# A change to a kernel

A Trainium2 kernel in raw Bass. Each change is traced through the code before it is run; then its result is given, and at the end why.

## The inputs

From the reference program:

~~~python
kernel_name = 'mk_gnn_preln_d4_gnn_r8_87c4cf'
~~~

The reference program's inputs, by name, type and shape:

~~~text
x: float32 [6250, 128]
src: int32 [206250]
dst: int32 [206250]
edge_attr_128: float32 [206250, 128]
edge_attr_2: float32 [206250, 2]
edge_weight: float32 [206250]
L1_gnn_mW1: float32 [258, 128]
L1_gnn_mb1: float32 [128]
L1_gnn_mW2: float32 [128, 128]
L1_gnn_mb2: float32 [128]
L1_gnn_uW1: float32 [256, 128]
L1_gnn_ub1: float32 [128]
L1_gnn_uW2: float32 [128, 128]
L1_gnn_ub2: float32 [128]
L1_gnn_gamma: float32 [128]
L1_gnn_beta: float32 [128]
L2_gnn_weight: float32 [128, 128]
L2_gnn_bias: float32 [128]
L3_gnn_W1: float32 [3, 128, 128]
L3_gnn_b1: float32 [3, 128]
L3_gnn_g1: float32 [3, 128]
L3_gnn_be1: float32 [3, 128]
L3_gnn_W2: float32 [3, 128, 128]
L3_gnn_b2: float32 [3, 128]
L3_gnn_g2: float32 [3, 128]
L3_gnn_be2: float32 [3, 128]
~~~

## The kernel

This version passes the check below. Parts that the changes do not touch are left out, as marked.

~~~python
from contextlib import ExitStack
import concourse.bass as bass
from concourse import mybir
FP32 = mybir.dt.float32
I32 = mybir.dt.int32
ALU = mybir.AluOpType
ACT = mybir.ActivationFunctionType
ENG = mybir.EngineType
NODES = 6250
EDGES = 206250
F = 128
P = 128
BLOCKS = -(-NODES // P)
# ... lines 14 to 17 left out
TROWS = SG * P
STEPS = TROWS
U = 16
QUAD = 4
QUADS = U // QUAD
AHEAD = 2 * QUAD
BODIES = STEPS // U
SLOTS = 8
PARTS = 3
# ... lines 27 to 30 left out
LAYERS = 3
CHUNK = 4
CHUNKS = BLOCKS // CHUNK
C1 = CHUNKS + 1
WN = 2
WCOLS = WN * BLOCKS
# ... lines 37 to 42 left out
WSLOT = 2 * P
# ... lines 44 to 46 left out
HSLOTS = 3
WPAD = 4 * -(-WCOLS // 4)
BF16 = mybir.dt.bfloat16
NP = BLOCKS * P
# ... lines 51 to 57 left out
QN = STEPS // QUAD
# ... lines 59 to 62 left out
EARLY_CHUNKS = 11
# ... lines 64 to 66 left out
EWN = 6
def group_schedule():
# ... lines 69 to 76 left out
    at += [STEPS + v for v in range(len(groups) - k)]
    return groups, at
GROUPS_OF, GROUP_STEP = group_schedule()
GROUP_AT = {step: k for k, step in enumerate(GROUP_STEP)}
EXTRA = sum(step >= STEPS for step in GROUP_STEP)
LAST_SRC = EARLY_CHUNKS * CHUNK
# ... lines 83 to 88 stand in the diff
    if m < QN:
        return list(range(m * QUAD, (m + 1) * QUAD))
    return [step for step in (STEPS + (m - QN) * 2, STEPS + (m - QN) * 2 + 1) if step < STEPS + EXTRA]
WINDOW_LOADS = {}
for _k, _step in enumerate(GROUP_STEP):
    _n = position_of(GROUP_STEP[_k - EWN]) + 4 if _k >= EWN else position_of(_step) - 4
    WINDOW_LOADS.setdefault(_n, []).append(_k)
def uses(*names):
    table, n = {}, 0
    for pos in range(POSITIONS):
        for name in names:
            b = BLOCK_DONE.get(pos - LAG[name])
            if b is not None:
# ... lines 102 to 107 left out
assert WCH * WGC == WG and BODIES * U == STEPS and CHUNKS * CHUNK + 1 == BLOCKS and CHUNKS % 2 == 0 and TROWS >= TILES
def build_gnn(nc, x, rec, dst_rows, ends, sup_ends, attr128, attr2, mW1, mb1, mW2, mb2, uW1, ub1, uW2, ub2, gamma, beta,
              W2g, bias2g, L3W1T, L3b1, L3g1, L3be1, L3W2T, L3b2, L3g2, L3be2, out):
    ctx = ExitStack()
    with ctx:
# ... lines 113 to 117 left out
        weight_mat = nc.dram_tensor("weight_mat", (BLOCKS, P, NP), FP32).ap()
        count_mat = nc.dram_tensor("count_mat", (BLOCKS, P, NP), BF16).ap()
# ... lines 120 to 124 left out
        x_tab = nc.dram_tensor("x_tab", (NP, F), FP32).ap()
        tables = [nc.dram_tensor(f"table{k}", (NODES, F), FP32).ap() for k in range(2)]
        X = sb("X", [P, BLOCKS, F])
        H = sb("H", [P, BLOCKS, F])
        ACC = sb("ACC", [P, BLOCKS, 2 * F + 1])
        T1 = sb("T1", [P, BLOCKS, F])
        BIG = sb("BIG", [P, 2 * NP])
# ... lines 132 to 150 left out
        REL_WT = sb("REL_WT", [P, 2 * TROWS])
# ... lines 152 to 164 left out
        LOF = BIG[:, 0:WG * P].rearrange("p (g j c) -> p g j c", j=WN, c=HALF)
        CODEF = BIG[:, WG * P:2 * WG * P].rearrange("p (g j c) -> p g j c", j=WN, c=HALF)
        WF = T1f[:, NP - WG * P:NP].rearrange("p (g j c) -> p g j c", j=WN, c=HALF)
# ... lines 168 to 174 left out
        OA = OA_.bitcast(BF16).rearrange("p (s w c) -> p s w c", s=HSLOTS, w=HW)
        OH = [flat.bitcast(BF16).rearrange("p (k w c) -> p k w c", k=1 + PARTS, w=HW) for flat in (OH0_, OH1_, WT[:, 0:HOT])]
        WST = WST_.bitcast(BF16).rearrange("p (a k w j) -> p a k w j", a=2, k=2 + PARTS, w=WPB)
# ... lines 178 to 181 left out
        PT = BIG[:, 2 * NP - SG * PARTS * P:2 * NP].bitcast(BF16).rearrange("p (g k e) -> p g k e", k=2 * PARTS, e=P)
# ... lines 183 to 185 left out
        def of_parts(flat):
            return flat[:, 0:3 * NP // 2].bitcast(BF16).rearrange("p (b k f) -> p b k f", k=3, f=F)
        HP = [of_parts(BIG), of_parts(ACCf)]
        CIN = [REL_WT[:, 0:NP // 2].bitcast(BF16), BIG[:, 3 * NP // 2:2 * NP].bitcast(BF16), ACCf[:, 3 * NP // 2:2 * NP].bitcast(BF16)]
# ... lines 190 to 195 left out
        FW = [BIG[:, w * 2 * FSRC * P:(w + 1) * 2 * FSRC * P] for w in range(FW_FIRST)]
        FW += [BIG[:, 3 * NP // 2 + w * 2 * FSRC * P:3 * NP // 2 + (w + 1) * 2 * FSRC * P] for w in range(2)]
        FW += [NODE[:, 0:2 * FSRC, :].rearrange("p k f -> p (k f)")]
# ... lines 199 to 210 left out
        mW1s = sb("mW1s", [P, 2 * F])
        wc = sb("wc", [P, F])
# ... lines 213 to 215 left out
        mW2s = sb("mW2s", [P, F])
        uW1s = sb("uW1s", [P, 2, F])
        uW2s = sb("uW2s", [P, F])
        Wgs = sb("Wgs", [P, F])
        lw1 = sb("lw1", [P, F])
        lw2 = sb("lw2", [P, F])
        bc = {}
# ... lines 223 to 230 stand in the diff
        be1c = sb("be1c", [P, LAYERS])
        w2i = early(WG, I32)
        wnode = early(WN * WG).rearrange("p (j g) -> p j g", g=WG)
        tw = early(WG)
# ... lines 235 to 264 left out
        RS = BIG[:, 2 * NP - SG * 3 * P:2 * NP].rearrange("p (g c r) -> p g c r", c=P, r=3)
        RELF = BIG[:, 0:SG * P].rearrange("p (g c) -> p g c", c=P)
        SRCF = BIG[:, SG * P:2 * SG * P].rearrange("p (g c) -> p g c", c=P)
        cmp = T2[:, 2 * SG * P:2 * SG * P + SG * (BLOCKS - 1)].rearrange("p (g b) -> p g b", b=BLOCKS - 1)
        PP = [ctx.enter_context(nc.psum_tensor(f"ps{k}", [P, 1024], FP32)) for k in range(4)]
        PS = [PP[k // 2][:, k % 2 * 512:(k % 2 + 1) * 512] for k in range(8)]
        waits_passed = sem("waits_passed")
        consts, ident_zero = sem("consts"), sem("ident_zero")
        x_in, weights_in, layer_in = sem("x_in"), sem("weights_in"), sem("layer_weights_in")
# ... lines 274 to 279 left out
        staged, slots_free = sem("indices_staged"), sem("slots_free")
        sum_ready, acc_ready = sem("step_sum_ready"), sem("acc_initialised")
# ... lines 282 to 292 left out
        p_ps, p_sb, q_sb = sem("pq_in_psum"), sem("p_in_sbuf"), sem("q_in_sbuf")
# ... lines 294 to 316 left out
        cblk_in = [sem(f"count_block_in{k}") for k in range(3)]
        wsum_ps, wsum_used, csum_ps, osum_ready = sem("dense_sum_ready"), sem("dense_sum_used"), sem("count_sum_ready"), sem("out_sum_ready")
# ... lines 319 to 321 left out
        parts_ready = sem("h_parts_ready")
        general_sum, general_slots, general_hot, general_staged, general_init = (
            sem("general_sum_ready"), sem("general_slots_free"), sem("general_onehot_ready"), sem("general_indices_staged"), sem("general_pad"))
        x_stored_in, fin_ps, fin_free, FIN0, STORED = regs_in, wsum_ps, wsum_used, BLOCKS + 2, 128 + 16
        general_out = sem("general_table_stored")
        general_gathered = [sem(f"general_gathered{k}") for k in range(SLOTS)]
        rows_added = sem("gathered_rows_added")
        t_std, xr_used = sem("t_std_ready"), sem("x_row_used")
        xn_aggr, xn_std, xn_norm, newh = sem("new_x_mean_var_ready"), sem("new_x_std_ready"), sem("new_x_scale_ready"), sem("new_h_ready")
        counts_ready, node_step, t_aggr = general_sum, general_hot, general_staged
# ... lines 332 to 338 stand in the diff
        def chunks(eng, body):
            with eng.Fori(0, CHUNKS // 2) as i:
                body(i * 2, CHUNK, 0)
# ... lines 342 to 358 left out
        def due(n, name, body):
            b = BLOCK_DONE.get(n - LAG[name])
            if b is not None:
# ... lines 362 to 379 left out
        def blk(array, c, nb):
            return array[:, bass.ds(c * CHUNK, nb), :]
# ... lines 382 to 456 left out
        def _(sp):
            sp.dma_start(DLBI, sup_ends.broadcast_to([P, SUPS])).then_inc(dlb_in, 16)
            sp.dma_start(dlasti[:, :], ends).then_inc(dlast_in, 16)
            sp.dma_start(X[:, 0:BLOCKS - 1, :], x[0:(BLOCKS - 1) * P, :].rearrange("(b p) f -> p b f", p=P)).then_inc(x_in, 16)
            sp.wait_ge(acc_ready, 1)
            sp.dma_start(X[0:LAST, BLOCKS - 1, :], x[(BLOCKS - 1) * P:NODES, :]).then_inc(x_in, 16)
            for to, of in ((mW1s[:, 0:F], mW1[0:F, :]), (mW1s[:, F:2 * F], mW1[F:2 * F, :]),
                           *((wc[j * 6 + c * 3:j * 6 + c * 3 + 3, :], mW1[2 * F + c:2 * F + c + 1, :].broadcast_to([3, F])) for j in range(PARTS) for c in range(2)),
                           (mW2s[:, :], mW2), (uW1s[:, 0, :], uW1[0:F, :]), (uW1s[:, 1, :], uW1[F:2 * F, :]), (uW2s[:, :], uW2),
                           (Wgs[:, :], W2g), (bc["mb1"][:, :], mb1.partition_broadcast(P)), (bc["mb2"][:, :], mb2.partition_broadcast(P)),
                           (bc["ub2"][:, :], ub2.partition_broadcast(P)), (bc["gamma"][:, :], gamma.partition_broadcast(P)),
                           (bc["beta"][:, :], beta.partition_broadcast(P)), (bc["bias2g"][:, :], bias2g.partition_broadcast(P)),
                           (ub1c[:, :], ub1.rearrange("(f a) -> f a", a=1))):
                if to.tensor is wc:
                    sp.wait_ge(a18_clear, 1)
                sp.dma_start(to, of).then_inc(weights_in, 16)
# ... lines 473 to 478 left out
            for k in range(2):
                sp.dma_start(body_tab[k, 0:BODIES, 0:AHEAD], step_tab[k, 0:STEPS].rearrange("(i u) -> i u", u=U)[:, 0:AHEAD]).then_inc(regs_in, 16)
                sp.dma_start(body_tab[k, 0:BODIES, AHEAD:AHEAD + U], step_tab[k, AHEAD:AHEAD + STEPS].rearrange("(i u) -> i u", u=U)).then_inc(regs_in, 16)
                sp.dma_start(body_tab[k, BODIES:BODIES + 1, 0:AHEAD], step_tab[k:k + 1, STEPS:STEPS + AHEAD]).then_inc(regs_in, 16)
# ... lines 483 to 490 left out
            def store_block(b, par, i):
                sp.wait_ge(group_out, (b + 1) * GROUPS + BANKS)
                sp.dma_start(weight_mat[b, :, :], WB[par]).then_inc(mat_out[par], 16)
                sp.dma_start(count_mat[b, :, :], CB[par]).then_inc(mat_out[par], 16)
# ... lines 495 to 497 left out
                sp.wait_ge(mat_out[1], 32 * 24)
            def load_counts():
                def load(l, b, k):
# ... lines 501 to 506 stand in the diff
                        load(l, 2, 0)
                        sp.wait_ge(csum_ps, l * BLOCKS + 2)
                        load(l, 3, 1)
                    with sp.Fori(2 if l else 1, BLOCKS // 2) as i:
                        for par in range(2):
                            sp.wait_ge(csum_ps, l * BLOCKS + (i * 2 + par - 1))
                            load(l, i * 2 + par, par)
                    sp.wait_ge(csum_ps, l * BLOCKS + BLOCKS - 2)
                    load(l, BLOCKS - 1, 0)
                    if l + 1 < LAYERS:
                        if l == 0:
                            sp.wait_ge(attr_moved, C1)
                            sp.wait_ge(parts_ready, C1)
                        load(l + 1, 0, 2)
                        sp.wait_ge(csum_ps, l * BLOCKS + BLOCKS - 1)
                        load(l + 1, 1, 1)
            def general_table(array, signal, count):
                wait_alone(sp, signal, count)
                node_store(sp, tables[0], array, general_out)
# ... lines 526 to 529 left out
            sp.dma_start(x_tab.rearrange("(b p) f -> p b f", p=P), X[:, :, :]).then_inc(x_stored_in, 16)
# ... lines 531 to 538 left out
            def attr_rows(i, q, first):
                sp.wait_ge(slots_free, i * U + (q + 1) * QUAD)
                for u in range(q * QUAD, (q + 1) * QUAD):
                    sp.dma_start(HE[:, u, F:2 * F], attr128[bass.ds(first[u], P), :]).then_inc(attr_in[q], 16)
            def attr_half(i, q, first):
                sp.wait_ge(slots_free, i * U + (q + 1) * QUAD)
                for u in range(q * QUAD, q * QUAD + QUAD // 2):
                    sp.dma_start(HE[:, u, F:2 * F], attr128[bass.ds(first[u], P), :]).then_inc(attr_in[q], 16)
            def edge_window(k):
                c, d = GROUPS_OF[k]
                if k >= EWN:
                    sp.wait_ge(sum_ready, GROUP_STEP[k - EWN] + 1)
                sp.dma_start(EW[k % EWN], weight_mat[d, :, c * CHUNK * P:(c + 1) * CHUNK * P]).then_inc(ew_in[k % EWN], 16)
            def x_row(b):
                if b >= 2:
# ... lines 554 to 564 stand in the diff
                first = None
                for n in range(POSITIONS):
                    i, q = n // QUADS, n % QUADS
                    if n < QN and q == 0:
                        first = body_values(ENG.SP, 1, i, EDGES - P, 0, U)
                    if 0 < n < QN:
                        attr_half(i, q, first)
                    if n == 0:
                        attr_rows(i, q, first)
# ... lines 574 to 579 stand in the diff
                sp.wait_ge(sum_ready, STEPS + EXTRA)
                final_window(FW_FIRST + 1)
# ... lines 582 to 591 stand in the diff
                    first = registers(ENG.SP, start_row, i, EDGES - P)
                    for q in range(0, QUADS, 2):
# ... lines 594 to 608 stand in the diff
            two_ways(sp, overfull, load_counts, general_tables)
            edges = (0, 16, 32, 44, BLOCKS - 1)
            for lo, hi in zip(edges, edges[1:]):
                sp.wait_ge(out_ready, hi)
                sp.dma_start(out[lo * P:hi * P, :].rearrange("(b p) f -> p b f", p=P), X[:, lo:hi, :]).then_inc(out_stored, 16)
            sp.wait_ge(out_ready, BLOCKS)
            sp.dma_start(out[(BLOCKS - 1) * P:NODES, :], X[0:LAST, BLOCKS - 1, :]).then_inc(out_stored, 16)
            sp.wait_ge(out_stored, 16 * len(edges))
        @block.gpsimd
        def _(pool):
# ... lines 619 to 649 left out
            pool.sem_inc(slots_free, U)
            pool.sem_inc(general_slots, SLOTS)
            pool.wait_ge(wcopied, WCOPIES)
            def staged_block(b, par, i):
                at = bass.ds(b * WPB, WPB)
                over4 = lambda flat: flat.rearrange("p (w a) -> p w a", a=1).broadcast_to([P, WPB, 4])
                first = lambda k: WST[:, par, k, :, 0]
# ... lines 657 to 661 left out
                pool.tensor_tensor(WS[:, 0, :], WW[:, at], first(2), ALU.subtract).then_inc(part_staged, 1)
# ... lines 663 to 665 left out
                pool.tensor_tensor(WS[:, 1, :], WS[:, 0, :], first(3), ALU.subtract).then_inc(part_staged, 1)
# ... lines 667 to 677 left out
            def gathers(table, at, staged, slots, done):
                stage(0, 0, staged)
                with pool.Fori(0, BODIES) as i:
                    for q in range(QUADS):
                        stage(i * U + (q + 1) * QUAD, (q + 1) % QUADS, staged)
                        pool.wait_ge(staged, at * STAGED + (i * 4 + q + 1))
                        wait_alone(pool, slots, at * STEPS + (i * U + (q + 1) * QUAD))
# ... lines 685 to 689 left out
            def general(at):
                wait_alone(pool, general_out, (at + 1) * 32)
# ... lines 692 to 717 left out
            def h_plus(c, nb):
                pool.wait_ge(hT_ps, HT_PS["old", c])
                pool.tensor_tensor(blk(H, c, nb), blk(H, c, nb), wide("ub2", nb), ALU.add).then_inc(s_ready, 1)
            def x_plus(c, nb):
                pool.tensor_tensor(blk(X, c, nb), blk(X, c, nb), wide("beta", nb), ALU.add).then_inc(s_ready, 1)
            def bias_init(c, nb):
                pool.wait_ge(hT_ps, HT_PS["new", c])
                pool.tensor_copy(blk(H, c, nb), wide("bias2g", nb)).then_inc(s_ready, 1)
# ... lines 726 to 735 left out
            def next_parts():
# ... lines 737 to 742 left out
                for l in range(LAYERS - 1):
                    to = HP[(l + 1) % 2]
# ... lines 745 to 762 left out
        def _(act):
# ... lines 764 to 811 left out
            def group_copies(b, par, i):
                act.wait_ge(mat_out[par], i * 32)
                act.wait_ge(wsum_ps, b + 1)
                for q in range(GROUPS):
                    act.wait_ge(group_ps, b * GROUPS + q + 1 + RING)
                    for k, to, done in ((0, CB[par], count_out), (1, WB[par], group_out)):
                        of = group_banks(q).rearrange("p (w z) -> p w z", z=WSLOT)[:, :, k * WCOLS:(k + 1) * WCOLS]
# ... lines 819 to 848 left out
            def attr_rows(i, q):
                first = registers(ENG.Activation, start_row, i, EDGES - P, -q * QUAD, QUAD)
# ... lines 851 to 853 left out
            def attr_half(i, q):
                first = body_values(ENG.Activation, 1, i, EDGES - P, -q * QUAD - QUAD // 2, QUAD // 2)
# ... lines 856 to 965 left out
            def final_chunks():
                def root(c, nb):
                    own = slice(c * CHUNK, c * CHUNK + nb)
                    act.wait_ge(xn_aggr, BLOCKS + c + 1)
                    act.activation(rstd[:, own], MV[:, own, 1], ACT.Sqrt, bias=epsc[:, 0:1]).then_inc(xn_std, 1)
                def final_h(c, nb):
                    act.wait_ge(xn_norm, BLOCKS + c + 1)
                    for b in range(c * CHUNK, c * CHUNK + nb):
                        last = act.activation(H[:, b, :], X[:, b, :], ACT.Relu, bias=nmr[:, b:b + 1], scale=rstd[:, b:b + 1])
                    last.then_inc(newh, 1)
                def high_part(c, nb):
                    act.wait_ge(newh, BLOCKS + c + 1)
                    act.activation(HP[0][:, c * CHUNK:c * CHUNK + nb, 0, :], blk(H, c, nb), ACT.Copy).then_inc(part1, 1)
                def second_part(c, nb):
                    act.wait_ge(part2, c + 1)
                    act.activation(HP[0][:, c * CHUNK:c * CHUNK + nb, 1, :], ACC[:, c * CHUNK:c * CHUNK + nb, 0:F], ACT.Copy).then_inc(part3, 1)
# ... lines 982 to 986 left out
            def edge_way():
                for n in range(POSITIONS):
# ... lines 989 to 995 left out
                    due(n, "t_aggr", t_root)
                    due(n, "x_new", x_root)
                    due(n, "x_norm", block_new_h)
# ... lines 999 to 1006 stand in the diff
                    reused(act, z_ps, l, v)
                    act.activation(NB_OT[par], PS[2][:, 0:P], ACT.Copy).then_inc(oT_sb, 1)
                def gelu_z(v, par, _):
                    act.wait_ge(zT_ps, done(v))
                    reused(act, y_ps, l, v)
                    act.activation(NB_ZT[par], PS[3][:, 0:P], ACT.Gelu, bias=be1c[:, l:l + 1], scale=g1c[:, l:l + 1]).then_inc(zT_sb, 1)
# ... lines 1013 to 1023 left out
        def _(pe):
# ... lines 1025 to 1029 left out
            for k in range(3 * SG):
# ... lines 1031 to 1033 left out
                of = (SRCF[:, k // 3, :], RELF[:, k // 3, :], RS[:, k // 3, :, 2])[k % 3]
                pe.transpose(PS[k % 4][:, 0:P], of, ident[:, :]).then_inc(turned, 1)
            for k in range(WCOPIES):
# ... lines 1037 to 1040 left out
                for g in range(k // 3 * 4, min(k // 3 * 4 + 4, WG)):
                    of = (LOF, CODEF, WF)[k % 3][:, g, :, :].rearrange("p j c -> p (j c)")
                    mm = pe.transpose(PS[k % 4][:, g % 4 * P:(g % 4 + 1) * P], of, ident[:, :])
# ... lines 1044 to 1049 left out
            def windows(b, par, products):
                for q in range(GROUPS):
# ... lines 1052 to 1055 left out
                    for j in range(QW):
                        w = half * QW + j
                        one, hot = OA[:, g % HSLOTS, w, :], OH[g % HSLOTS]
                        to = group_banks(q)[:, j * WSLOT:j * WSLOT + 2 * WCOLS].rearrange("p (k c) -> p k c", k=2)
# ... lines 1060 to 1086 left out
            def step_sums(at):
                with pe.Fori(0, BODIES) as i:
                    for u in range(U):
                        pe.wait_ge(general_gathered[u % SLOTS], (at * BODIES + i) * 32 + 16 * (u // SLOTS + 1))
                        pe.wait_ge(general_hot, at * STEPS + (i * U + u + 1))
# ... lines 1092 to 1100 left out
            def times(ready, offset, ps, sb_, arrayT, weights, pair, base=0, bias=None):
                def body(c, nb, par):
                    pe.wait_ge(ready, c + offset)
                    pe.wait_ge(sb_, base + c)
                    for j in range(nb):
                        to = PS[pair + par][:, j * P:(j + 1) * P]
# ... lines 1107 to 1136 left out
            pe.wait_ge(q_sb, C1 + 1)
            def edge_rows(i, q, b, again_):
# ... lines 1139 to 1142 left out
                for u in range(QUAD):
                    to = PS[q % 2][:, u * F:(u + 1) * F]
# ... lines 1145 to 1151 left out
            def edge_sum(step, k, u):
                pe.wait_ge(slots_free, step + (1 + U - QUAD))
                return pe.matmul(PS[4 + u][:, 0:2 * F + 1], D[k * QUAD + u], HE[:, k * QUAD + u, :], start=True, stop=True)
            def pe_quad(i, q, b, on):
                if on(0):
                    edge_rows(i, q, b, on(2))
                if on(1):
                    hidden_ready(i, q - 1)
                    for u in range(QUAD):
                        edge_sum(i * U + ((q - 1) * QUAD + u), (q - 1) % QUADS, u).then_inc(sum_ready, 1)
# ... lines 1162 to 1184 left out
            def update(c, nb):
# ... lines 1186 to 1189 left out
                pe.matmul(PS[4][:, 0:nb * P], uW1s[:, 1, :], cols(T2, c, nb), start=False, stop=True).then_inc(u_ps, 1)
# ... lines 1191 to 1226 left out
            def block_agg(b):
                pe.wait_ge(node_free, NODE_USES["turned", b])
                pe.wait_ge(dsum_free, SUM_USES["agg", b] - 1)
                pe.matmul(PS[3][:, 0:F], T1[:, b, :], mW2s[:, :], start=True, stop=True).then_inc(dsum_ps, 1)
# ... lines 1231 to 1234 left out
            def block_hidden(b):
                pe.wait_ge(node_free, max(NODE_USES["hidden", b] - 1, NODE_USES["agg_turned", b]))
                pe.matmul(PS[2][:, 0:P], uW1s[:, 0, :], OLD_T[b % 2], start=True, stop=False)
                pe.matmul(PS[2][:, 0:P], uW1s[:, 1, :], T1[:, b, :], start=False, stop=True).then_inc(node_ps, 1)
            def block_out(b):
                pe.wait_ge(node_free, NODE_USES["hidden", b])
                pe.wait_ge(dsum_free, SUM_USES["out", b] - 1)
                pe.matmul(PS[3][:, 0:F], T1[:, b, :], uW2s[:, :], start=True, stop=True).then_inc(dsum_ps, 1)
# ... lines 1243 to 1249 left out
            def weight_group(k, u):
                c, d = GROUPS_OF[k]
                pe.wait_ge(ew_in[k % EWN], 16 * (k // EWN + 1))
                if d == 0:
                    pe.wait_ge(node_free, NODE_USES["support", (c + 1) * CHUNK - 1])
# ... lines 1255 to 1275 stand in the diff
                    i, q = n // QUADS, n % QUADS
                    if n < QN and q == 0:
                        got = body_values(ENG.PE, 0, i, BLOCKS - 1, 0, U)
                    if n < QN:
# ... lines 1280 to 1282 left out
                    if n >= 1:
                        for step in steps_of(n - 1):
                            if step < STEPS:
                                mm = edge_sum(step, (n - 1) % QUADS, step % QUAD)
                            else:
                                pe.wait_ge(slots_free, step + (1 + U - QUAD))
                            if step in GROUP_AT:
                                mm = weight_group(GROUP_AT[step], step % QUAD)
                            mm.then_inc(sum_ready, 1)
# ... lines 1292 to 1300 left out
            def stages(l):
# ... lines 1302 to 1307 left out
                def times_w1(v, par):
                    pe.wait_ge(oT_sb, done(v))
                    reused(pe, z_sum, l, v)
                    pe.matmul(PS[4 + par][:, 0:F], NB_OT[par], L_W1[l], start=True, stop=True).then_inc(z_ps, 1)
# ... lines 1312 to 1316 left out
                def times_w2(v, par):
                    pe.wait_ge(zT_sb, done(v))
                    reused(pe, y_sum, l, v)
                    pe.matmul(PS[6 + par][:, 0:F], NB_ZT[par], L_W2[l], start=True, stop=True).then_inc(y_ps, 1)
                return ((1, turn_sum), (2, times_w1), (3, turn_z), (4, times_w2))
            def node_products(l, b):
# ... lines 1323 to 1342 stand in the diff
                node_products(0, 1)
            def next_layer_start(l):
                known, lead = C1 + (l - 1) * BLOCKS, 44
                pe.wait_ge(cblk_in[1], (l * (BLOCKS // 2) + 1) * 16)
                reused(pe, osum_ready, l, 1)
                for n, (first, last) in enumerate(((0, 15), (15, 30), (30, lead))):
                    pe.wait_ge(parts_ready, known + last)
                    count_products(l, 1, 1, first, last)
                    node_products(l - 1, BLOCKS + n)
                pe.wait_ge(cblk_in[2], l * 16)
                reused(pe, osum_ready, l, 0)
                count_products(l, 0, 2, 0, 15)
                node_products(l - 1, BLOCKS + 3)
                count_products(l, 0, 2, 15, lead)
                pe.wait_ge(parts_ready, known + BLOCKS)
                count_products(l, 0, 2, lead, BLOCKS)
                count_products(l, 1, 1, lead, BLOCKS)
# ... lines 1360 to 1365 stand in the diff
                        first_layer_start()
                    for b in range(2, 6):
                        products(l, b, b % 2, b // 2 + 1)
# ... lines 1369 to 1373 left out
                                body(i * 2 + (par - lag), (par - lag) % 2)
                    products(l, BLOCKS - 1, 0, BLOCKS // 2 + 1)
                    node_products(l, BLOCKS - 1)
# ... lines 1377 to 1386 stand in the diff
            links = [0]
            def link(ins):
                ins.then_inc(link_done, 1)
                links[0] += 1
                dve.wait_ge(link_done, links[0])
            for s in (q_sb, agg_sb, o_sb, sup_sb):
# ... lines 1393 to 1397 left out
            def statistics(array, n, wait=None, base=None):
                if wait is None:
# ... lines 1400 to 1407 left out
                for k, step in enumerate(steps):
                    step().then_inc(aggr_done, 1)
                    dve.wait_ge(aggr_done, ((n - 1) * len(steps) if base is None else base) + (k + 1))
# ... lines 1411 to 1415 left out
            dve.memset(wc[:, :], 0.0).then_inc(a18_clear, 1)
            link(dve.memset(X[:, BLOCKS - 1, :], 0.0))
# ... lines 1418 to 1493 left out
            def attr_rest(k):
                dve.wait_ge(at_high, 2 * (k + 1))
                for c in range(2):
                    to = PT[:, :, c * PARTS + PARTS - 1, :] if k else ATv[:, :, :, c]
                    dve.tensor_tensor(to, ATv[:, :, :, c], PT[:, :, c * PARTS + k, :], ALU.subtract).then_inc(at_rest, 1)
# ... lines 1499 to 1597 left out
                    last = dve.tensor_tensor(T1[:, c * CHUNK + j, :], PS[4 + par][:, j * P:(j + 1) * P], bc["mb1"][:, :], ALU.add)
# ... lines 1599 to 1629 left out
            def dve_quad(i, q, b, on):
# ... lines 1631 to 1636 left out
                if on(2):
                    for u in range(QUAD):
                        sum_waits(i * U + ((q - 2) * QUAD + u))
                        to = ACC[:, b[q * QUAD + u], :]
# ... lines 1641 to 1694 left out
            def support_out(c, nb):
                dve.wait_ge(sup_ps, c + 1)
                dve.tensor_copy(blk(T1, c, nb), PS[7][:, 0:nb * P].rearrange("p (b f) -> p b f", f=F)).then_inc(sup_sb, 1)
            wide = lambda n, nb: bc[n][:, :].rearrange("p (a f) -> p a f", a=1).broadcast_to([P, nb, F])
            def general_way():
                pipeline(dve, 2, lagged, dve_quad)
                dve.wait_ge(slots_free, STEPS + U)
# ... lines 1702 to 1718 left out
                def relu_to_x(c, nb, par):
                    dve.scalar_tensor_tensor(blk(X, c, nb), blk(H, c, nb), 0.0, blk(X, c, nb), ALU.max, ALU.add).then_inc(s_ready, 1)
# ... lines 1721 to 1723 left out
                per_block(lambda b: dve.bn_stats(ST[:, b, :], X[:, b, :]).then_inc(stats_done, 1))
# ... lines 1725 to 1731 left out
            def edge_step(step, b):
                bank_ = PS[4 + step % QUAD]
                dve.wait_ge(sum_ready, step + 1)
                if step < STEPS:
                    to = ACC[:, b, :]
                    if step - 1 in GROUP_AT:
                        dve.wait_ge(rows_summed, SUMMED0 + GROUP_AT[step - 1] + 1)
                    else:
                        dve.wait_ge(slots_free, step + U)
                    if step in GROUP_AT:
                        dve.tensor_tensor(to, to, bank_[:, 0:2 * F + 1], ALU.add).then_inc(rows_summed, 1)
                    else:
                        dve.tensor_tensor(to, to, bank_[:, 0:2 * F + 1], ALU.add).then_inc(slots_free, 1)
                if step in GROUP_AT:
                    c, d = GROUPS_OF[GROUP_AT[step]]
                    if c:
                        dve.wait_ge(slots_free, GROUP_STEP[GROUP_AT[step] - BLOCKS] + 1 + U)
                    dve.tensor_tensor(X[:, d, :], bank_[:, 3 * F:4 * F], bc["bias2g"][:, :] if c == 0 else X[:, d, :], ALU.add).then_inc(slots_free, 1)
            def block_counts(b):
                own = slice(b, b + 1)
                dve.wait_ge(slots_free, DONE[b] * QUAD + U)
# ... lines 1753 to 1755 left out
            def block_agg(b):
                dve.wait_ge(dsum_ps, SUM_USES["agg", b])
                dve.wait_ge(counts_ready, b + 1)
                dve.scalar_tensor_tensor(ACC[:, b, 0:F], bc["mb2"][:, :], cn[:, b:b + 1], PS[3][:, 0:F], ALU.mult, ALU.add).then_inc(dsum_free, 1)
                dve.tensor_tensor(H[:, b, :], H[:, b, :], bc["ub2"][:, :], ALU.add).then_inc(node_step, 1)
                node_steps[0] += 1
            def block_t(b):
                par = b % 2
                dve.wait_ge(xrow_in[par], 16 * (b // 2 + 1))
                after(dve.tensor_tensor(X_ROW[par], X_ROW[par], bc["beta"][:, :], ALU.add))
# ... lines 1766 to 1770 left out
            def block_x(b):
                own, par = slice(b, b + 1), b % 2
                dve.wait_ge(t_aggr, b + 1)
                dve.wait_ge(t_std, b + 1)
                dve.scalar_tensor_tensor(ACC[:, b, 0:F], ACC[:, b, 0:F], MV[:, b, 0:1], bc["gamma"][:, :], ALU.subtract, ALU.mult)
# ... lines 1776 to 1780 left out
            def block_scale(b):
                own = slice(b, b + 1)
                dve.wait_ge(xn_std, b + 1)
                after(dve.reciprocal(rstd[:, own], rstd[:, own]))
                dve.scalar_tensor_tensor(nmr[:, own], MV[:, b, 0:1], -1.0, rstd[:, own], ALU.mult, ALU.mult).then_inc(xn_norm, 1)
# ... lines 1786 to 1792 stand in the diff
                    for b in range(c * CHUNK, c * CHUNK + nb):
                        last = dve.bn_stats(ST[:, b, :], X[:, b, :])
                    after(last)
# ... lines 1796 to 1798 left out
                def final_scale(c, nb):
                    own = slice(c * CHUNK, c * CHUNK + nb)
# ... lines 1801 to 1803 left out
                def rest(c, nb):
                    own = slice(c * CHUNK, c * CHUNK + nb)
                    dve.wait_ge(part1, c + 1)
                    dve.tensor_tensor(ACC[:, own, 0:F], blk(H, c, nb), HP[0][:, own, 0, :], ALU.subtract).then_inc(part2, 1)
                def third_part(c, nb):
                    own = slice(c * CHUNK, c * CHUNK + nb)
                    dve.wait_ge(part3, c + 1)
                    dve.tensor_tensor(HP[0][:, own, 2, :], ACC[:, own, 0:F], HP[0][:, own, 1, :], ALU.subtract).then_inc(parts_ready, 1)
# ... lines 1812 to 1847 left out
            def stages(l, out_sum):
                done = lambda v: l * BLOCKS + (v + 1)
                def stats_z(v, par, _):
                    dve.wait_ge(z_ps, done(v))
                    reused(dve, zT_ps, l, v)
                    dve.tensor_tensor(NB_Z[par], PS[4 + par][:, 0:F], L_B1[l], ALU.add).then_inc(z_sum, 1)
# ... lines 1854 to 1857 left out
                def stats_y(v, par, _):
                    dve.wait_ge(y_ps, done(v))
                    reused(dve, gelu_done, l, v)
                    dve.tensor_tensor(NB_Y[par], PS[6 + par][:, 0:F], L_B2[l], ALU.add).then_inc(y_sum, 1)
# ... lines 1862 to 1865 left out
                def shift_h(v, par, _):
                    reused(dve, yn_ready, l, v)
                    dve.tensor_tensor(NB_S[par], H[:, v, :], L_BE2[l], ALU.add).then_inc(h_shifted, 1)
# ... lines 1869 to 1873 left out
                def norm_y(v, par, _):
# ... lines 1875 to 1879 left out
                    dve.tensor_tensor(NB_Y[par], NB_Y[par], L_G2[l], ALU.mult).then_inc(y_scaled, 1)
                    dve.wait_ge(y_scaled, done(v))
                    dve.wait_ge(h_shifted, done(v))
                    dve.tensor_tensor(NB_Y[par], NB_Y[par], NB_S[par], ALU.add).then_inc(yn_ready, 1)
# ... lines 1884 to 1891 stand in the diff
                        dve.wait_ge(csum_ps, l * BLOCKS + (v + 1))
                        for n, k in enumerate((2, 1, 0)):
                            dve.wait_ge(csum_part, (l * BLOCKS + v) * 3 + (n + 1))
# ... lines 1895 to 1898 left out
            def general_layers():
                dve.wait_ge(layer_in, LAYERS * 128)
                dve.wait_ge(h_ready, 4 * C1)
                for l in range(LAYERS):
                    def out_init(c, nb, par):
                        dve.tensor_tensor(blk(T1, c, nb), blk(H, c, nb), ACC[:, bass.ds(c * CHUNK, nb), F:2 * F], ALU.add).then_inc(agg_sb, 1)
# ... lines 1905 to 1917 left out
def kernel(**inputs):
# ... lines 1919 to 1922 left out
    layout = {"L3_gnn_W1": lambda a: a.transpose(0, 2, 1).reshape(LAYERS * F, F),
              "L3_gnn_W2": lambda a: a.transpose(0, 2, 1).reshape(LAYERS * F, F),
              "L3_gnn_g1": lambda a: a.reshape(LAYERS * F, 1),
              "L3_gnn_be1": lambda a: a.reshape(LAYERS * F, 1)}
# ... lines 1927 to 1945 left out
~~~

## The check

Each version is built for the chip and then run in the instruction-level simulator with its race detector on. The run must end, and the outputs must be finite and agree with the reference within bounds. A version can fail by a data race, a semaphore race, a deadlock, NaN or inf, wrong values, a read of memory that it has not written, or a refusal by the build. The simulator fills memory that was never written with NaN and refuses most reads of bytes that still belong to an earlier tile. The race detector takes semaphore waits and drains, with what follows from them, as order. Queue order serves between TensorE's matmuls and transposes, except in the row-tile case below; on another engine it does not order a compute instruction's write after an earlier compute instruction's read, whatever the distance. It also counts as data races, when nothing orders them, two engines on one PSUM bank and 32-partition quadrant, reads included; two matmuls from different row tiles of one tiling mode into one bank and quadrant; and two Pool instructions in which different Q7 cores both read or both write the same 16 partitions, the cores being counted from each operand's start partition. A wait on an engine's compute instruction covers its earlier compute instructions. Most reads of SBUF or PSUM bytes last written under another tensor's name are refused, padding included.

## Change 1, to the kernel above

~~~diff
--- before.py
+++ after.py
@@ -83,6 +83,10 @@
 FSRC = BLOCKS - LAST_SRC
 FWINS = -(-BLOCKS // 2)
 FW_FIRST = 7
+FW_SLOT = [0, 1, 2, 3, 4, 5, 6, 7, 8, 9, 3, 4, 5, 6, 7, 8, 9, 5, 6, 7, 8, 9, 7, 8, 9]
+FW_USE = [FW_SLOT[:w].count(FW_SLOT[w]) for w in range(FWINS)]
+FW_BEFORE = [max([v for v in range(w) if FW_SLOT[v] == FW_SLOT[w]], default=None) for w in range(FWINS)]
+COUNTS_BEHIND = 4
 def position_of(step):
     return step // QUAD if step < STEPS else QN + (step - STEPS) // 2
 def steps_of(m):
@@ -223,8 +227,8 @@
         for n in ("mb1", "mb2", "ub2", "gamma", "beta", "bias2g", "g2", "be2"):
             bc[n] = sb("bc_" + n, [P, F])
         ub1c = sb("ub1c", [P, 1])
-        layer_set = ((lw1, lw2, wc, mW2s, bc["g2"], bc["be2"]),
-                     (mW1s[:, 0:F], mW1s[:, F:2 * F], uW1s[:, 0, :], uW1s[:, 1, :], uW2s, bc["mb1"]),
+        layer_set = ((lw1, lw2, wc, bc["mb1"], bc["g2"], bc["be2"]),
+                     (mW1s[:, 0:F], mW1s[:, F:2 * F], uW1s[:, 0, :], uW1s[:, 1, :], uW2s, mW2s),
                      (bc["mb2"], bc["ub2"], bc["gamma"], bc["beta"], Wgs, bc["bias2g"]))
         L_W1, L_W2, L_B1, L_B2, L_G2, L_BE2 = ([own[k][:, :] for own in layer_set] for k in range(6))
         g1c = sb("g1c", [P, LAYERS])
@@ -332,7 +336,9 @@
         means_ready, node_ps, node_free, dsum_ps, dsum_free = s_ready, sT_ps, aT_ps, u_ps, sup_ps
         xrow_in, (rows_summed, SUMMED0) = [agg_ps, o_ps], (part_done, 2)
         ew_in = general_gathered[0:EWN]
-        fw_first_in, fw_in = general_out, [general_gathered[EWN], general_gathered[EWN + 1], general_init]
+        fw_edge = [None] * 4 + [len(GROUPS_OF) - EWN + j for j in range(EWN)]
+        fw_in = [general_out, general_gathered[EWN], general_gathered[EWN + 1], general_init] + [ew_in[k % EWN] for k in fw_edge[4:]]
+        fw_base = [0] * 4 + [16 * (k // EWN + 1) for k in fw_edge[4:]]
         gathered, GATHERED0 = chunk_in[0:QUADS], 16 * WGC * (WN + 1)
         attr_in = [sem(f"attr_in{k}") for k in range(QUADS)]
         copied = (hT_sb, p_sb, q_sb, sT_sb, agg_sb, aT_sb, u_sb, o_sb, sup_sb)
@@ -501,6 +507,9 @@
                     sp.dma_start(CIN[k], count_mat[b, :, :]).then_inc(cblk_in[k], 16)
                 sp.wait_ge(fin_ps, FIN0 + BLOCKS)
                 load(0, 1, 1)
+                sp.wait_ge(layer_in, 128)
+                layer_loads(1)
+                layer_loads(2)
                 for l in range(LAYERS):
                     if l:
                         sp.wait_ge(csum_ps, l * BLOCKS)
@@ -554,11 +563,19 @@
                     sp.wait_ge(xr_used, b - 1)
                 sp.dma_start(X_ROW[b % 2], x_tab[b * P:(b + 1) * P, :]).then_inc(xrow_in[b % 2], 16)
             def final_window(w):
-                slot = w if w < FW_FIRST else FW_FIRST + (w - FW_FIRST) % 3
+                slot = FW_SLOT[w]
+                if fw_edge[slot] is not None and FW_USE[w] == 0:
+                    sp.wait_ge(sum_ready, GROUP_STEP[fw_edge[slot]] + 1)
                 n = min(2, BLOCKS - 2 * w)
                 sp.dma_start(FW[slot][:, 0:n * FSRC * P].rearrange("p (d s) -> p d s", d=n),
-                             weight_mat[2 * w:2 * w + n, :, LAST_SRC * P:NP].rearrange("d p s -> p d s")).then_inc(
-                    fw_first_in if w < FW_FIRST else fw_in[slot - FW_FIRST], 16)
+                             weight_mat[2 * w:2 * w + n, :, LAST_SRC * P:NP].rearrange("d p s -> p d s")).then_inc(fw_in[slot], 16)
+            def layer_loads(l):
+                one, span = slice(l, l + 1), slice(l * F, (l + 1) * F)
+                for to, of in ((L_W1[l], L3W1T[span, :]), (L_W2[l], L3W2T[span, :]),
+                               (L_B1[l], L3b1[one, :].broadcast_to([P, F])), (L_B2[l], L3b2[one, :].broadcast_to([P, F])),
+                               (L_G2[l], L3g2[one, :].broadcast_to([P, F])), (L_BE2[l], L3be2[one, :].broadcast_to([P, F])),
+                               (g1c[:, one], L3g1[span, :]), (be1c[:, one], L3be1[span, :])):
+                    sp.dma_start(to, of).then_inc(layer_in, 16)
             def edge_loads():
                 sp.wait_ge(table_out, TABLE_PIECES * 16)
                 sp.wait_ge(x_stored_in, STORED)
@@ -574,6 +591,9 @@
                     for k in WINDOW_LOADS.get(n, ()):
                         edge_window(k)
                     due(n, "x_row", x_row)
+                    if n == 5 * QUADS:
+                        sp.wait_ge(q_sb, C1 + 1)
+                        layer_loads(0)
                 sp.wait_ge(sum_ready, STEPS)
                 for w in range(FW_FIRST + 1):
                     final_window(w)
@@ -582,10 +602,9 @@
                 sp.wait_ge(node_free, ALL_NODE_USES)
                 sp.wait_ge(xr_used, BLOCKS)
                 final_window(FW_FIRST + 2)
+                sp.dma_start(CIN[0], count_mat[0, :, :]).then_inc(cblk_in[0], 16)
                 for w in range(FW_FIRST + 3, FWINS):
-                    if w == FWINS - 5:
-                        sp.dma_start(CIN[0], count_mat[0, :, :]).then_inc(cblk_in[0], 16)
-                    sp.wait_ge(fin_ps, FIN0 + 2 * (w - 3) + 2)
+                    sp.wait_ge(fin_ps, FIN0 + 2 * FW_BEFORE[w] + 2)
                     final_window(w)
             def general_loads():
                 with sp.Fori(0, BODIES) as i:
@@ -594,15 +613,12 @@
                         attr_rows(i, q, first)
                 general_table(T1, sup_sb, C1 + 1)
                 sp.wait_ge(s_ready, 4 * C1)
+                layer_loads(0)
             two_ways(sp, overfull, edge_loads, general_loads)
-            for l in range(LAYERS):
-                one, span = slice(l, l + 1), slice(l * F, (l + 1) * F)
-                for to, of in ((L_W1[l], L3W1T[span, :]), (L_W2[l], L3W2T[span, :]),
-                               (L_B1[l], L3b1[one, :].broadcast_to([P, F])), (L_B2[l], L3b2[one, :].broadcast_to([P, F])),
-                               (L_G2[l], L3g2[one, :].broadcast_to([P, F])), (L_BE2[l], L3be2[one, :].broadcast_to([P, F])),
-                               (g1c[:, one], L3g1[span, :]), (be1c[:, one], L3be1[span, :])):
-                    sp.dma_start(to, of).then_inc(layer_in, 16)
             def general_tables():
+                sp.wait_ge(layer_in, 128)
+                layer_loads(1)
+                layer_loads(2)
                 general_table(H, h_ready, 4 * C1)
                 for l in range(1, LAYERS):
                     general_table(H, gelu_done, l * BLOCKS)
@@ -999,8 +1015,8 @@
                     due(n, "mean", block_mean)
                 final_chunks()
             two_ways(act, overfull, edge_way, general_way)
-            act.wait_ge(layer_in, LAYERS * 128)
             for l in range(LAYERS):
+                act.wait_ge(layer_in, LAYERS * 128 if l else 128)
                 done = lambda v, l=l: l * BLOCKS + (v + 1)
                 def turned_sum(v, par, _):
                     act.wait_ge(oT_ps, done(v))
@@ -1255,21 +1271,30 @@
                 for j in range(CHUNK):
                     mm = pe.matmul(PS[4 + u][:, 3 * F:4 * F], EW[k % EWN][:, j * P:(j + 1) * P], T1[:, c * CHUNK + j, :], start=(j == 0), stop=(j == CHUNK - 1))
                 return mm
+            def count_products(l, par, k, first, last):
+                for h in range(first, last):
+                    mm = pe.matmul(PS[par][:, 0:3 * F], CIN[k][:, h * P:(h + 1) * P], HP[l % 2][:, h, :, :].rearrange("p k f -> p (k f)"),
+                                   start=(h == 0), stop=(h == BLOCKS - 1))
+                if last == BLOCKS:
+                    mm.then_inc(csum_ps, 1)
             def final_products():
                 pe.wait_ge(node_free, ALL_NODE_USES)
+                pe.wait_ge(slots_free, STEPS + EXTRA + U)
                 for d in range(BLOCKS):
                     c, w = d // CHUNK, d // 2
-                    slot_ = w if w < FW_FIRST else FW_FIRST + (w - FW_FIRST) % 3
-                    if d == 0:
-                        pe.wait_ge(fw_first_in, 16 * FW_FIRST)
-                    if d % 2 == 0 and w >= FW_FIRST:
-                        pe.wait_ge(fw_in[slot_ - FW_FIRST], 16 * ((w - FW_FIRST) // 3 + 1))
+                    if d % 2 == 0:
+                        pe.wait_ge(fw_in[FW_SLOT[w]], fw_base[FW_SLOT[w]] + 16 * (FW_USE[w] + 1))
                     if d % CHUNK == 0 and c >= 2:
                         pe.wait_ge(fin_free, FIN0 + c - 1)
                     for j in range(FSRC):
-                        mm = pe.matmul(PS[c % 2][:, d % CHUNK * F:(d % CHUNK + 1) * F], FW[slot_][:, (d % 2 * FSRC + j) * P:(d % 2 * FSRC + j + 1) * P],
+                        mm = pe.matmul(PS[4 + c % 2][:, d % CHUNK * F:(d % CHUNK + 1) * F], FW[FW_SLOT[w]][:, (d % 2 * FSRC + j) * P:(d % 2 * FSRC + j + 1) * P],
                                        T1[:, LAST_SRC + j, :], start=(j == 0), stop=(j == FSRC - 1))
                     mm.then_inc(fin_ps, 1)
+                    if (d % CHUNK == CHUNK - 1 or d == BLOCKS - 1) and c >= COUNTS_BEHIND:
+                        if c == COUNTS_BEHIND:
+                            pe.wait_ge(cblk_in[0], 16)
+                        pe.wait_ge(parts_ready, c - COUNTS_BEHIND + 1)
+                        count_products(0, 0, 0, (c - COUNTS_BEHIND) * CHUNK, (c - COUNTS_BEHIND + 1) * CHUNK)
             def edge_way():
                 got = None
                 for n in range(POSITIONS):
@@ -1323,20 +1348,13 @@
                 for lag, body in stages(l):
                     if 0 <= b - lag < BLOCKS:
                         body(b - lag, (b - lag) % 2)
-            def count_products(l, par, k, first, last):
-                for h in range(first, last):
-                    mm = pe.matmul(PS[par][:, 0:3 * F], CIN[k][:, h * P:(h + 1) * P], HP[l % 2][:, h, :, :].rearrange("p k f -> p (k f)"),
-                                   start=(h == 0), stop=(h == BLOCKS - 1))
-                if last == BLOCKS:
-                    mm.then_inc(csum_ps, 1)
             def products(l, b, par, nth):
                 pe.wait_ge(cblk_in[par], (l * (BLOCKS // 2) + nth) * 16)
                 reused(pe, osum_ready, l, b)
                 count_products(l, par, par, 0, BLOCKS)
             def first_layer_start():
-                pe.wait_ge(cblk_in[0], 16)
                 pe.wait_ge(fin_free, FIN0 + C1)
-                for c in range(C1):
+                for c in range(C1 - COUNTS_BEHIND, C1):
                     pe.wait_ge(parts_ready, c + 1)
                     count_products(0, 0, 0, c * CHUNK, min((c + 1) * CHUNK, BLOCKS))
                 products(0, 1, 1, 1)
@@ -1360,6 +1378,7 @@
                 node_products(l, 1)
             def dense_layers():
                 for l in range(LAYERS):
+                    pe.wait_ge(layer_in, LAYERS * 128 if l else 128)
                     if l:
                         next_layer_start(l)
                     else:
@@ -1377,10 +1396,10 @@
                 for b in range(BLOCKS, BLOCKS + 4):
                     node_products(LAYERS - 1, b)
             def general_layers():
+                pe.wait_ge(layer_in, LAYERS * 128)
                 for l in range(LAYERS):
                     step_sums(l + 2)
                     staggered(pe, tuple((lag, lambda v, par, _, body=body: body(v, par)) for lag, body in stages(l)))
-            pe.wait_ge(layer_in, LAYERS * 128)
             two_ways(pe, overfull, dense_layers, general_layers)
         @block.vector
         def _(dve):
@@ -1786,7 +1805,7 @@
             def final_chunks():
                 def final_x(c, nb):
                     dve.wait_ge(fin_ps, FIN0 + c * CHUNK + nb)
-                    dve.tensor_tensor(blk(X, c, nb), blk(X, c, nb), PS[c % 2][:, 0:nb * F].rearrange("p (b f) -> p b f", f=F), ALU.add).then_inc(fin_free, 1)
+                    dve.tensor_tensor(blk(X, c, nb), blk(X, c, nb), PS[4 + c % 2][:, 0:nb * F].rearrange("p (b f) -> p b f", f=F), ALU.add).then_inc(fin_free, 1)
                     dve.wait_ge(fin_free, FIN0 + c + 1)
                     after(dve.scalar_tensor_tensor(blk(X, c, nb), blk(X, c, nb), 0.0, blk(H, c, nb), ALU.max, ALU.add))
                 def final_stats(c, nb):
@@ -1884,8 +1903,8 @@
                 staggered(dve, ((0, out_sum), (2, stats_z), (4, stats_y), (4, shift_h), (2, norm_z), (4, norm_y)))
             def dense_layers():
                 dve.wait_ge(attr_moved, C1)
-                dve.wait_ge(layer_in, LAYERS * 128)
                 for l in range(LAYERS):
+                    dve.wait_ge(layer_in, LAYERS * 128 if l else 128)
                     def out_sum(v, par, _):
                         reused(dve, oT_ps, l, v)
                         dve.tensor_tensor(NB_O[par], H[:, v, :], T1[:, v, :], ALU.add).then_inc(csum_part, 1)
~~~

### Trace

1. Hunks in order.
 - FW_SLOT, FW_USE, FW_BEFORE, COUNTS_BEHIND=4: ten slots for 25 windows.
 - layer_set: bc["mb1"] and mW2s swap places between layers 0 and 1.
 - fw_in, fw_base, fw_edge: final windows take one semaphore per slot, six of them reused from ew_in.
 - SP load_counts: layer_loads(1) and (2) after fin_ps. SP final_window uses the slot table.
 - SP edge_loads: layer_loads(0) at n == 20; the CIN[0] load moves ahead of window 10.
 - SP general side: the three layers' loads are split.
 - ACT, PE and DVE: layer_in waits of 128, then 384.
 - PE: final products move to PS[4+c%2], and count products for chunks 0 to 8 are interleaved in PS[0]. first_layer_start keeps chunks 9 to 12. DVE final_x reads PS[4+c%2].

2. Sizes: BLOCKS=49, C1=13, NP=6272, FSRC=5, FWINS=25, one slot 1280 fp32 columns. Slots 0 to 6 are BIG[0:8960], slots 7 and 8 are BIG[9408:11968], slot 9 is NODE. FW_SLOT has 10+7+5+3=25 entries. Slot 3 takes windows 3, 10; slot 4: 4, 11; slot 5: 5, 12, 17; slot 6: 6, 13, 18; slot 7: 7, 14, 19, 22; slots 8 and 9 likewise.

3. Does a reload overwrite a window still being read? Window 10 waits `FIN0 + 2 * FW_BEFORE[w] + 2` = FIN0+8, after blocks 6 and 7. Window 17 waits FIN0+26, after blocks 24 and 25 of window 12. Window 24 waits FIN0+44, after window 21. Each wait names only products of earlier windows, so SP cannot block itself. Closed by fin_ps.

4. HP[0] is BIG[0:9408], 768 columns per chunk, written by ACT and DVE once final_x(c) has seen windows up to 2c+1. Does it hit a live window?
 - Chunk 3 covers 2304..3071, slots 1 and 2; windows up to 7 are done.
 - Chunk 5 begins at 3840, slot 3, last window 10; windows up to 11 are done.
 - Chunk 6 touches slot 4, last window 11; done to 13.
 - Chunk 8 covers 6144..6911 and touches slot 5, last window 17; done to exactly 17.
 - Chunk 10 enters slot 6, last window 18; done to 21.
 - Chunk 12 ends at 9407, below slot 7.
 The table fits tightly and no overlap is left.

5. Reused semaphores. Groups are 11 chunks by 49 = 539. Slots 4..9 map to k=533..538. For 533, ew_in[5] has had 89 loads and fw_base is 16*89; for 534..538, 16*90. Could a final load feed an edge wait? The first use waits `sum_ready, GROUP_STEP[fw_edge[slot]] + 1`, reached after PE passed the wait for that very group. Slots 0..3 use general_out, general_gathered[6], [7] and general_init, all with base 0; the old code already used these four in this branch. PE waits base+16*(use+1), and the next load of a slot waits for the earlier window's product, so only one load per semaphore is in flight. No semaphore race.

6. Do the added sum_ready waits block SP? SP reaches them after its POSITIONS loop has issued every edge window and x row, so PE can finish all 539 groups without it. No cycle.

7. Banks. PS[4] and PS[5] were edge-sum banks read by DVE. PE now waits `slots_free, STEPS + EXTRA + U`: Pool gives U, DVE gives one per step below STEPS that has no group and one per group. A step with a group increments rows_summed for its ACC add and slots_free for its X add. The total is STEPS+EXTRA+U, so the wait is reachable, and DVE reads of the banks are finished. Reuse by chunk c waits FIN0+c-1, the release of chunk c-2. Later times_w1 writes PS[4+par], after `fin_free, FIN0 + C1`.

8. PS[0] for counts: its last use was edge_rows, whose results had to be evacuated before the final edge sums. Final products now sit in PS[4] and PS[5], so the open count group shares no bank with them and no start flag clears its has_written bits (the Trainium skill, PSUM, makes clearing per bank and quadrant). The group starts at h=0 and stops at h=48 with csum_ps incremented once. Chunks 0..8 come at c=4..12; at c=12 the condition holds once, at d=48. Then range(9, 13) finishes.

9. Could `parts_ready, c - 3` hang PE? At c=4 PE has issued chunks 0..4 and waits for third_part(0). DVE can run its iterations 0..4. A hang needs third_part to lag final_x by five chunks or more. The DVE and ACT lag tables for final_chunks are left out. Five DVE stages, final_x with lag 0, are consistent with a lag of at most 4. SP does not wait on parts here. The printed lines show no cycle.

10. CIN[0] in REL_WT now loads after `sum_ready, STEPS + EXTRA`, node_free and xr_used. The step operands built from REL_WT were consumed by matmuls before that. PE waits cblk_in[0] 16 at c=4, and SP issues the load before window 10, so it does not wait for PE. The removed wait in first_layer_start is covered by this one on the same queue.

11. layer_loads(0) at n=20 overwrites lw1, lw2, wc, bc["mb1"], g2, be2. Is mb1 live? Its printed reader is the DVE add into T1 before the edge loop; `sp.wait_ge(q_sb, C1 + 1)` follows the projections. mW2s is live in block_agg and was moved away. wc: its readers are in left-out lines. It is the fp32 source of 18 rows laid out by PARTS, which suggests an early conversion, but if edge_rows reads it directly the values would break. No printed line shows that read.

12. layer_loads(1) overwrites mW1s, uW1s, uW2s, mW2s after fin_ps FIN0+BLOCKS, which covers PE's earlier reads. layer_loads(2) overwrites mb2, ub2, gamma, beta, Wgs, bias2g: the last bias2g read is ordered by slots_free, then PE, then fin_ps; gamma and beta reads precede support, under node_free and xr_used. layer_in: exactly eight DMAs before 128, then SP waits 128 before issuing sixteen more, so 128 and 384 are unambiguous.

13. General side: layer 0 loads after s_ready, the rest at the start of general_tables; PE and DVE wait 384. ACT waits 128 and then 384. layer_loads is defined before both callers run.

14. Forecast: a pass is likely. The riskiest new access is the early overwrite of wc and mb1, closed for mb1 by the q_sb wait; next is the parts_ready wait inside final_products, which holds if the lag is at most four. The slot table closes exactly at chunk 8.

Verdict before the run: it passes the check (chance of passing: 75 in 100).

### Result

The version passed the check. It also gave the right result on a Trainium2 chip.

## Why change 1 passed

A near version failed with a semaphore race:

~~~text
SemaphoreRace: PE (I-56348) waits for semaphore $235 general_gathered0 >= 1440, which can be met by SP (I-9371) (incremented it to 1440) and also by SP (I-9381) (incremented it to 1456): on hardware the wait may pass after either.
~~~

From that version to this one:

~~~diff
--- before.py
+++ after.py
@@ -337,6 +337,7 @@
         xrow_in, (rows_summed, SUMMED0) = [agg_ps, o_ps], (part_done, 2)
         ew_in = general_gathered[0:EWN]
-        fw_in = ew_in + [general_out, general_gathered[EWN], general_gathered[EWN + 1], general_init]
-        fw_base = [16 * len(range(j, len(GROUPS_OF), EWN)) for j in range(EWN)] + [0] * 4
+        fw_edge = [None] * 4 + [len(GROUPS_OF) - EWN + j for j in range(EWN)]
+        fw_in = [general_out, general_gathered[EWN], general_gathered[EWN + 1], general_init] + [ew_in[k % EWN] for k in fw_edge[4:]]
+        fw_base = [0] * 4 + [16 * (k // EWN + 1) for k in fw_edge[4:]]
         gathered, GATHERED0 = chunk_in[0:QUADS], 16 * WGC * (WN + 1)
         attr_in = [sem(f"attr_in{k}") for k in range(QUADS)]
@@ -564,4 +565,6 @@
             def final_window(w):
                 slot = FW_SLOT[w]
+                if fw_edge[slot] is not None and FW_USE[w] == 0:
+                    sp.wait_ge(sum_ready, GROUP_STEP[fw_edge[slot]] + 1)
                 n = min(2, BLOCKS - 2 * w)
                 sp.dma_start(FW[slot][:, 0:n * FSRC * P].rearrange("p (d s) -> p d s", d=n),
~~~

The easiest place to break is the reuse of `ew_in` for the final windows. Group 534 is the last one on `general_gathered0`. PE waits `16 * (k // EWN + 1)` = 1440 for it, and the next load on that semaphore makes 1456.

The near version gave slots 0 to 5 the edge semaphores, with bases of 1440 (1424 for the last). It issued window 0 behind `sp.wait_ge(sum_ready, STEPS)` and the waits of the edge windows before it, which reach no further than group 532, the one that `edge_window(538)` waits for. By the message, neither covers group 534, and 1456 was ordered neither behind PE's wait nor behind the increments which that wait counts. I-9371 is likely `edge_window(534)`, I-9381 likely `final_window(0)`, and I-56348 likely PE's wait in `weight_group`.

Here `fw_edge` gives slots 4 to 9 the groups 533 to 538. Slot 5 thus carries `general_gathered0`, and its first load waits `sp.wait_ge(sum_ready, GROUP_STEP[fw_edge[slot]] + 1)`. PE raises that value on the group's last matmul, behind its own `ew_in` wait. Slots 0 to 3 use semaphores with base 0.

The deciding rule is in the message: a wait must not be one that an increment it does not count can meet. Such an increment is safe when it is ordered after the wait or after the increments that the wait counts. The Trainium skill's DMA page adds that two DMAs in flight on one semaphore can fill a count before the first has landed. The near version on a chip: not run.

The trace in hindsight. The forecast was right. Step 5 decided it: it recounted the bases as 16*89 and 16*90 and quoted the `sum_ready` wait that orders each first reuse behind PE's wait. The slot arithmetic of steps 2 to 4 and the `slots_free` total of step 7 recount correctly.

A phrase in step 10 is false: "so it does not wait for PE". The `CIN[0]` load stands behind `sp.wait_ge(sum_ready, STEPS + EXTRA)`, which PE raises; it waits for no final product.

Step 9 guessed the pipeline lags of `final_chunks`. Step 11 rested on left-out readers of `wc`. The run settles both: no hang, and values within bounds. Step 14 ranked `wc`, `mb1` and `parts_ready` as the risks, while the near version broke on the reuse closed in step 5.

To carry over. When a change hands a DMA semaphore from one stream of loads to another, compute the last value that the old stream's consumer waits for. Then check that the first new load is issued only behind a signal which that consumer raises after its wait, or behind the completion of the loads which that wait counts.
